# A change to a kernel

A Trainium2 kernel in raw Bass. Each change is traced through the code before it is run; then its result is given, and at the end why.

## The inputs

The reference program's inputs, by name, type and shape:

~~~text
x: float32 [64, 32, 256]
itok_B_0_7: int32 [64]
fside_8xS_0: float32 [8, 32]
itok_B_0_15: int32 [64]
L0_cond_weights: float32 [8, 32, 32]
L0_ffn_U: float32 [8, 256, 64]
L0_ffn_V: float32 [8, 64, 256]
L0_ffn_W1: float32 [256, 256]
L0_ffn_b1: float32 [256]
L0_ffn_W2: float32 [256, 8]
L0_ffn_b2: float32 [8]
L1_cond_W: float32 [16, 256, 256]
L1_cond_b: float32 [16, 256]
L1_ffn_gate_w: float32 [64, 256]
L1_ffn_w_gate: float32 [64, 176, 256]
L1_ffn_w_up: float32 [64, 176, 256]
L1_ffn_w_down: float32 [64, 256, 176]
L1_ffn_sh_gate: float32 [352, 256]
L1_ffn_sh_up: float32 [352, 256]
L1_ffn_sh_down: float32 [256, 352]
~~~

## The kernel

This version passes the check below. Parts that the changes do not touch are left out, as marked.

~~~python
from contextlib import ExitStack
import concourse.bass as bass
from concourse import mybir
F32 = mybir.dt.float32
BF16 = mybir.dt.bfloat16
I32 = mybir.dt.int32
U32 = mybir.dt.uint32
ALU = mybir.AluOpType
ACT = mybir.ActivationFunctionType
AX = mybir.AxisListType
P = 128
B, S, D = 64, 32, 256
N = B * S
NS0, NS1 = 8, 16
K0, R0 = 8, 64
E, TOPK, F, FS = 64, 6, 176, 352
CAP = 2 * ((N * TOPK + E - 1) // E)
DC = D // P
G = 4
GT = N // G
TG = GT // P
TT = N // P
BG = B // G
BT = P // S
KR = K0 * R0
KC = KR // P
TJ = CAP // P
NROWS = N + TJ * P
SPACED = CAP + 1
SLOTS = E * SPACED
RW = 272
TOK, WGT, EID = D, D + 1, D + 1 + TOPK
QP = 32
K3 = 3 * QP
SR = 8
FR, FT = P, F - P
CU = 64
WROW = DC * (FR + CU + FT + FR) + D
SCH = [(0, P), (P, P), (2 * P, FS - 2 * P)]
UE = 4
UL = 16
LOOPS = E // UL - 1
EI = 8
SIZES = [P, 3 * P // 2, 2 * P, 5 * P // 2, CAP]
TWO, THREE = SIZES.index(P), SIZES.index(2 * P)
SIZE, LANDED, GATHERED = range(3)
assert TJ * P == CAP and G * GT == N
def program(nc, x, xT, idq0, idb0, idb1, w0, fs0, W1, b1, W2, b2, VT, UT, cW, cb, gT, wblk, wdt, sgu, sd, out):
    ctx = ExitStack()
    with ctx:
        def sb(name, shape, dt=F32):
            return ctx.enter_context(nc.sbuf_tensor(name, shape, dt))
        def sem(name):
            return ctx.enter_context(nc.semaphore(name))
        slots_d = nc.dram_tensor("slot_rows", [SLOTS, RW], F32).ap()
        acc = [nc.dram_tensor(f"acc{j}", [NROWS, D], F32).ap() for j in range(2)]
        ident = sb("ident", [P, P])
# ... lines 58 to 61 left out
        iota64 = sb("iota64", [P, E])
        e_off = sb("e_off", [P, E])
        pcol = sb("pcol", [P, 1])
        iota_i = sb("iota_i", [P, E], I32)
        e_off_i = sb("e_off_i", [P, E], I32)
        pcol_i = sb("pcol_i", [P, 1], I32)
        tokid = sb("tokid", [P, TT], I32)
        zrow = sb("zrow", [P, D])
        i_q0 = sb("i_q0", [P, TT], I32)
        f_q0 = sb("f_q0", [P, TT])
        i_b0 = sb("i_b0", [K3, B], I32)
        i_b1 = sb("i_b1", [K3, B], I32)
        f_b0 = sb("f_b0", [K3, B])
        f_b1 = sb("f_b1", [K3, B])
        pm = sb("pm", [K3, 1])
# ... lines 77 to 99 left out
        base = sb("base", [P, TT, D])
# ... lines 101 to 122 left out
        OH = sb("OH", [P, TOPK, TG * E])
        M = sb("M", [P, TG * E], BF16)
# ... lines 125 to 131 left out
        wall = hs[:, 0, 0:NS0 * S].rearrange("p (n s) -> p n s", s=S)
        gath0 = sil[:, 0, 0:TT * S].rearrange("p (t s) -> p t s", s=S)
        wb2 = sb("wb2", [P, 2, WROW])
        wt4 = sb("wt4", [P, UE, D])
        wb = [wb2[:, 0, :], wb2[:, 1, :]] + [t[:, :, :].rearrange("p k n -> p (k n)")[:, 0:WROW] for t in (h0T, hT)]
        wt = [wt4[:, i, :] for i in range(UE)]
        facts = sb("facts", [P, 3, E], I32)
        tiles_f = sb("tiles_f", [P, E])
        seen = sb("seen", [P, E])
        fl = sb("fl", [P, E])
        onesf = sb("onesf", [P, E])
        last_wait = sb("last_wait", [P, 2], I32)
        more = sb("more", [P, len(SIZES) - 1, E])
        sids = sb("sids", [P, SR, TJ], I32)
        wcol = sb("wcol", [P, SR, TJ])
        wk = sb("wk", [P, TJ, TOPK])
        cw_flat = cw[:, :, :, :].rearrange("p s k n -> p (s k n)")
        xg = cw_flat[:, 0:UE * TJ * RW].rearrange("p (u j d) -> p u j d", j=TJ, d=RW)
        xgT2 = sb("xgT2", [P, 2, DC, CAP])
        xgT = [xgT2[:, 0, :, :], xgT2[:, 1, :, :]] + [t[:, 0:DC * CAP].rearrange("p (k n) -> p k n", n=CAP) for t in (
            x_g[:, :, :].rearrange("p t d -> p (t d)"), xT_g[:, :, :].rearrange("p k n -> p (k n)"))]
        sg = sb("sg", [P, 2, CAP])
        blank = xgT2[:, :, :, :].rearrange("p b k n -> p (b k n)")[:, 0:TJ * RW].rearrange("p (j c) -> p j c", c=RW)
        hh = sb("hh", [P, 2, 2, CAP])
        yo = [t[:, b * TJ * D:(b + 1) * TJ * D].rearrange("p (j d) -> p j d", d=D)
              for t in (sil[:, :, :].rearrange("p c n -> p (c n)"), OH[:, :, :].rearrange("p k n -> p (k n)")) for b in range(2)]
        yin = [cw_flat[:, h * TT * D:(h + 1) * TT * D].rearrange("p (t d) -> p t d", d=D) for h in (1, 0)]
        assert UE * TJ * RW <= TT * D
        bank = [ctx.enter_context(nc.psum_tensor(f"bank{i}", [P, 512], F32)) for i in range(8)]
        bankb = bank[1][:, :].bitcast(BF16)
        COND = [6, 7, 2, 3]
        GUB = [4, 0, 2]
        def gcol(b, k, lo, n):
            o = k * (FR + CU + FT + FR) + lo
            return wb[b][:, o:o + n]
        def g_first(b, k): return gcol(b, k, 0, FR)
        def rest(b, k): return gcol(b, k, FR, CU + FT)
        def u_first(b, k): return gcol(b, k, FR + CU + FT, FR)
        def down_first(b): return wb[b][:, WROW - D:WROW]
        s_tick = sem("tick")
        s_const = sem("consts_made")
        s_dve0 = sem("dve_setup")
        s_ids = sem("ids_loaded")
        s_wall = sem("mix_weights_loaded")
        s_w = sem("layer_weights_loaded")
        s_ws = sem("shared_weights_loaded")
        s_init = sem("slot_tokens_initialised")
        s_x = sem("x_loaded")
        s_xT = sem("xT_loaded")
        s_mix = sem("mixed_in_psum")
        s_h0 = sem("h0_ready")
        s_hp = sem("hidden_in_psum")
        s_h = sem("hidden_ready")
# ... lines 185 to 230 left out
        s_xg = [sem(f"expert_rows_loaded{i}") for i in range(UE)]
        s_xp = sem("tokensT_in_psum")
        s_xs = sem("tokensT_ready_scalar")
        s_xv = sem("tokensT_ready_vector")
# ... lines 235 to 237 left out
        s_dp = sem("down_in_psum")
        s_ys = sem("rows_ready_scalar")
        s_yv = sem("rows_ready_vector")
        s_acc = [sem(f"rows_added{j}") for j in range(2)]
        s_yin = [[sem(f"sums{j}_loaded{q}") for q in range(G)] for j in range(2)]
        s_wz = sem("short_weights_padded")
        s_fin = sem("output_ready")
        s_out = sem("output_stored")
        def by_tiles(eng, size, work):
            with eng.If(size > THREE):
                work(3)
            with eng.Else():
                with eng.If(size > TWO):
                    work(2)
                with eng.Else():
                    work(1)
        def notes(eng, shift=1):
            known = {}
            def get(what, e, u):
                if (what, u) not in known:
                    known[what, u] = eng.value_load(facts[0:1, what, bass.ds(e, 1)], min_val=0, max_val=16 * (TJ * E + TJ))
                return known[what, u]
            def start(e, u):
                if u == (LOOPS * UL + shift if isinstance(e, int) else shift):
                    known.clear()
            return get, start
        def all_steps(eng, step, shift=1):
            for e in range(shift):
                step(e, e, first=True)
            with eng.Fori(0, LOOPS) as i:
                for u in range(shift, UL + shift):
                    step(i * UL + u, u)
            for e in range(LOOPS * UL + shift, E):
                step(e, e)
# ... lines 272 to 274 left out
        def _(sp):
            sp.dma_start(i_q0[:, :], idq0).then_inc(s_ids, 16)
            sp.dma_start(i_b0[:, :], idb0.to_broadcast([K3, B])).then_inc(s_ids, 16)
            sp.dma_start(i_b1[:, :], idb1.to_broadcast([K3, B])).then_inc(s_ids, 16)
            for q in range(BT):
                sp.dma_start(wall[q * S:(q + 1) * S], w0.rearrange("n c d -> c n d")).then_inc(s_wall, 16)
# ... lines 281 to 284 left out
            sp.dma_start(W2s[:, :, :], W2.rearrange("(k p) n -> p k n", p=P)).then_inc(s_w, 16)
            sp.dma_start(b2s[:, :], b2.rearrange("(a n) -> a n", a=1).to_broadcast([P, K0])).then_inc(s_w, 16)
            sp.dma_start(VTs[:, :, :], VT.rearrange("(k p) n -> p k n", p=P)).then_inc(s_w, 16)
            sp.dma_start(xT_g[:, :, :], xT[:, 0:GT].rearrange("(k p) n -> p k n", p=P)).then_inc(s_xT, 16)
# ... lines 289 to 291 left out
            def cond_weights(g, t):
                for q in range(BT):
                    m = t * BT + q
                    which = sp.value_load(i_b1[0:1, g * BG + m:g * BG + m + 1], min_val=0, max_val=NS1 - 1)
                    sp.dma_start(cw[:, m, :, :], cW[bass.ds(which, 1), :, :].rearrange("a (k p) n -> p (a k) n", p=P)).then_inc(s_cw[t], 16)
            sp.wait_ge(s_ids, 48)
            for t in range(TG):
                cond_weights(0, t)
            sp.dma_start(sgus[:, :, :, :], sgu.rearrange("(k p) a n -> p k a n", p=P)).then_inc(s_ws, 16)
            for c, (lo, n) in enumerate(SCH):
                sp.dma_start(sds[0:n, c, :], sd[lo:lo + n, :]).then_inc(s_ws, 16)
            def weights(e, b):
                sp.dma_start(wb[b], wblk[bass.ds(e, 1), :, :].rearrange("a p n -> p (a n)")).then_inc(s_wb[b], 16)
                sp.dma_start(wt[b][0:FT], wdt[bass.ds(e, 1), :, :].rearrange("a p n -> p (a n)")).then_inc(s_wb[b], 16)
            for g in range(G - 1):
                sp.wait_ge(s_mix, 2 * g + 2)
# ... lines 308 to 313 left out
            sp.wait_ge(s_wz, 1)
            weights(0, 0)
            weights(1, 1)
            sp.wait_ge(s_up, DC * G)
            weights(2, 2)
            weights(3, 3)
            sp.wait_ge(s_flags, 1)
            for q in range(2):
                sp.wait_ge(s_scat[q], 16 * TOPK * TG * G // 2)
            get, start = notes(sp, 0)
            def loads(e, u):
                def load(j):
                    sp.dma_start(xg[:, u % UE, j, :], slots_d[bass.ds(e * SPACED + j * P, P), :]).then_inc(s_xg[u % UE], 16)
                size = get(SIZE, e, u)
                load(0)
                with sp.If(size > TWO):
                    load(1)
                    with sp.If(size > THREE):
                        load(2)
            def rows_free(e):
                sp.wait_ge(s_xp, 2 * e + 2)
                sp.wait_ge(s_ids2, 2 * e + 2)
                sp.sem_inc(s_tick, 1)
            for e in range(UE):
                loads(e, e)
# ... lines 339 to 341 left out
            def step(e, u):
                start(e, u)
                if not (isinstance(e, int) and e >= E - UE):
                    sp.wait_ge(s_dp, 2 * e + 2)
                    sp.sem_inc(s_tick, 1)
                    weights(e + UE, u % UE)
                if not (isinstance(e, int) and e >= E - UE - 3):
                    rows_free(e + 3)
                    loads(e + UE + 3, u + UE + 3)
            all_steps(sp, step, 0)
            for j in range(2):
                sp.wait_ge(s_land, LAND0 + E + 1 + j)
                for q in range(G):
                    sp.dma_start(yin[j][:, q * TG:(q + 1) * TG, :], acc[j][q * GT:(q + 1) * GT, :].rearrange("(t p) d -> p t d", p=P))\
                      .then_inc(s_yin[j][q], 16)
            for q in range(G):
                sp.wait_ge(s_fin, q + 1)
                sp.dma_start(out[q * GT:(q + 1) * GT, :].rearrange("(t p) d -> p t d", p=P), base[:, q * TG:(q + 1) * TG, :]).then_inc(s_out, 16)
            sp.wait_ge(s_out, 16 * G)
        @block.gpsimd
        def _(pool):
            pool.sem_inc(s_land, LAND0)
            pool.memset(ident[:, :], 0.0)
            pool.memset(tri[:, :], 1.0)
            pool.memset(sel[:, :], 1.0)
            pool.memset(onesb[:, :], 1.0)
            pool.memset(blank[:, :, :], 0.0)
            pool.iota(e_off_i[:, :], [[SPACED, E]], base=0, channel_multiplier=0)
            pool.iota(iota_i[:, :], [[1, E]], base=0, channel_multiplier=0)
            pool.memset(onesf[:, :], 1.0)
            pool.iota(pcol_i[:, :], [[0, 1]], base=0, channel_multiplier=1)
            pool.iota(tokid[:, :], [[P, TT]], base=0, channel_multiplier=1).then_inc(s_const, 1)
            pool.wait_ge(s_const, 1)
            pool.affine_select(out=ident[:, :], in_=ident[:, :], compare_op=ALU.not_equal, fill=1.0, base=0,
                               pattern=[[-1, P]], channel_multiplier=1)
            pool.affine_select(out=tri[:, :], in_=tri[:, :], compare_op=ALU.is_gt, fill=0.0, base=0,
                               pattern=[[1, P]], channel_multiplier=-1).then_inc(s_const, 1)
            selv = sel[:, :].rearrange("p (k r) -> p k r", r=R0)
            pool.affine_select(out=selv, in_=selv, compare_op=ALU.is_ge, fill=0.0, base=0,
                               pattern=[[-3, K0], [0, R0]], channel_multiplier=1)
            pool.iota(blank[:, :, TOK].bitcast(I32), [[1, TJ]], base=N, channel_multiplier=TJ).then_inc(s_const, 1)
            pool.wait_ge(s_const, 3)
            pool.affine_select(out=selv, in_=selv, compare_op=ALU.is_ge, fill=0.0, base=2,
                               pattern=[[3, K0], [0, R0]], channel_multiplier=-1)
            pool.tensor_copy(identb[:, :], ident[:, :]).then_inc(s_const, 1)
            pool.wait_ge(s_fs3, 1)
            for lo, hi in ((0, BG), (BG, B)):
                pool.tensor_tensor(bias0[:, lo:hi, :], f_b0[:, lo:hi].unsqueeze(2).to_broadcast([K3, hi - lo, S]),
                                   fs3[:, :].unsqueeze(1).to_broadcast([K3, hi - lo, S]), ALU.mult).then_inc(s_bias0, 1)
            pool.memset(zrow[:, :], 0.0).then_inc(s_const, 1)
            pool.memset(wt4[:, :, :], 0.0).then_inc(s_wz, 1)
            pool.memset(hh[:, :, :, :], 0.0).then_inc(s_hz, 1)
            pool.wait_ge(s_x1, 2)
            pool.wait_ge(s_const, 5)
            for j in range(2):
                pool.dma_start(acc[j].rearrange("(p r) d -> p r d", p=P),
                               zrow[:, :].unsqueeze(1).to_broadcast([P, NROWS // P, D])).then_inc(s_acc[j], 16)
            pool.wait_ge(s_init, 16 * E // EI)
            for g in range(G):
                if g:
                    pool.wait_ge(s_scat[(g - 1) % 2], ((g - 1) // 2 + 1) * 16 * TOPK * TG)
                pool.wait_ge(s_pair, g + 1)
                for t in range(TG):
                    for k in range(TOPK):
                        pool.indirect_dma_start(slots_d, bass.IndirectOffsetOnAxis(sli[:, g % 2, k, t:t + 1], 0),
                                                ctok[:, g % 2, t, :], None, bounds_check=SLOTS - 1, oob_is_err=False)\
                            .then_inc(s_scat[g % 2], 16)
            pool.wait_ge(s_flags, 1)
            get, start = notes(pool, 0)
            def scatters(e, u):
                def scatter(j):
                    pool.indirect_dma_start(acc[u % 2], bass.IndirectOffsetOnAxis(sids[:, u % SR, j:j + 1], 0),
                                            yo[u % UE][:, j, :], None, compute_op=ALU.add).then_inc(s_acc[u % 2], 16)
                size, landed = get(SIZE, e, u), get(LANDED, e, u)
                pool.wait_ge(s_acc[u % 2], landed)
                pool.sem_inc(s_land, 1)
                pool.wait_ge(s_ys, 2 * e + 2)
                pool.sem_inc(s_tick, 1)
                scatter(0)
                pool.wait_ge(s_ys, 2 * e + 3)
                pool.wait_ge(s_yv, e + 2)
                pool.sem_inc(s_tick, 1)
                with pool.If(size > TWO):
                    scatter(1)
                    with pool.If(size > THREE):
                        scatter(2)
            def step(e, u):
                start(e, u)
                scatters(e, u)
            all_steps(pool, step, 0)
            landed = [pool.value_load(last_wait[0:1, j:j + 1], min_val=1, max_val=16 * (TJ * E + TJ)) for j in range(2)]
            for j in range(2):
                pool.wait_ge(s_acc[j], landed[j])
                pool.sem_inc(s_land, 1)
        @block.scalar
        def _(act):
            act.sem_inc(s_ys, 1)
            def hidden(g):
                act.wait_ge(s_mix, 2 * g + 1)
                act.activation(h0T[:, 0, :], bank[0][:, :], ACT.Copy).then_inc(s_h0, 1)
                for c in range(DC):
                    act.wait_ge(s_hp, 2 * g + 1 + c)
                    act.activation(hT[:, c, :], bank[2 + c][:, :], ACT.Relu, bias=b1s[:, c:c + 1]).then_inc(s_h, 1)
            def group(g):
                act.wait_ge(s_e, g + 1)
                act.activation(alp[:, :, :], lg[:, :, :], ACT.Exp).then_inc(s_eo, 1)
                act.wait_ge(s_aTp, g + 1)
                act.activation(alT[:, :], bankb[0:3 * K0, 0:GT], ACT.Copy).then_inc(s_aT, 1)
                for c in range(KC):
                    act.wait_ge(s_sp, KC * g + c + 1)
                    if c >= 2:
                        act.wait_ge(s_z, KC * g + c - 1)
                    act.activation(spread[:, c % 2, :], bank[2 + c % 2][:, :], ACT.Copy).then_inc(s_spr, 1)
                for h in range(2):
                    act.wait_ge(s_x1p, 2 * g + h + 1)
                    act.activation(base[:, g * TG + 2 * h:g * TG + 2 * h + 2, :],
                                   bank[4 + h][:, :].rearrange("p (t d) -> p t d", d=D), ACT.Copy).then_inc(s_base, 1)
                if g >= 2:
                    act.wait_ge(s_scat[g % 2], (g // 2) * 16 * TOPK * TG)
                for t in (0, 2):
                    act.wait_ge(s_cp, TG * g + t + 1)
                    act.activation(ctok[:, g % 2, t, 0:D], bank[COND[t]][:, 0:D], ACT.Copy).then_inc(s_cta, 1)
                act.wait_ge(s_cTp, 2 * g + 1)
                act.activation(cTs[:, g, :, 0:2 * P], bank[0][:, :].rearrange("p (k n) -> p k n", n=2 * P), ACT.Copy).then_inc(s_cTa, 1)
                act.wait_ge(s_m8, g + 1)
                act.activation(Lm[:, :, :], Lm[:, :, :], ACT.Exp).then_inc(s_m8e, 1)
                act.activation(v8m[:, :, :], v8m[:, :, :], ACT.Exp).then_inc(s_m8e, 1)
                if g < G - 1:
                    hidden(g + 1)
            hidden(0)
            act.wait_ge(s_const, 3)
            for e in range(0, E, EI):
                act.dma_start(slots_d.rearrange("(e q) c -> e q c", q=SPACED)[e:e + EI, 0:CAP, :].rearrange("e (p j) c -> p e (j c)", p=P, j=TJ),
                              blank[:, :, :].rearrange("p j c -> p (j c)").unsqueeze(1).to_broadcast([P, EI, TJ * RW])).then_inc(s_init, 16)
            for g in range(G):
                group(g)
            for g in range(G):
                for c, (lo, n) in enumerate(SCH):
                    act.wait_ge(s_sh, len(SCH) * g + c + 1)
                    if g:
                        act.wait_ge(s_hs, len(SCH) * (g - 1) + c + 1)
                    act.activation(sil[0:n, c, :], bank[GUB[c]][0:n, :], ACT.Silu).then_inc(s_sil, 1)
            def tokens(e, u):
                act.wait_ge(s_xp, 2 * e + 1)
                act.activation(xgT[u % UE][:, 0, :], bank[0][:, 0:CAP], ACT.Copy).then_inc(s_xs, 1)
            def step(e, u, first=False):
                act.wait_ge(s_gu, 3 * e + 1)
                act.activation(sg[:, 0, :], bank[2][:, 0:CAP], ACT.Silu).then_inc(s_sg, 1)
                act.wait_ge(s_gu, 3 * e + 2)
                act.activation(sg[0:FT, 1, :], bank[4][0:FT, 0:CAP], ACT.Silu).then_inc(s_sg, 1)
                if not first:
                    rows_out(e - 1, u - 1)
                if not (isinstance(e, int) and e >= E - 2):
                    tokens(e + 2, u + 2)
            def rows_out(e, u):
                act.wait_ge(s_ids2, 2 * e + 2)
                act.wait_ge(s_land, LAND0 + e - 1)
                for j in range(2):
                    act.wait_ge(s_dp, 2 * e + 1 + j)
                    act.activation(yo[u % UE][:, j, :], bank[5 + j][:, 0:D], ACT.Copy, scale=wcol[:, u % SR, j:j + 1]).then_inc(s_ys, 1)
            tokens(0, 0)
            tokens(1, 1)
# ... lines 504 to 506 left out
        def _(dve):
            v = nc.vector
            links = [0]
            def link(ins):
                links[0] += 1
                ins.then_inc(s_v, 1)
                dve.wait_ge(s_v, links[0])
            def mixed(g):
                dve.wait_ge(s_mix, 2 * g + 2)
                v.tensor_copy(h0T[:, 1, :], bank[1][:, :]).then_inc(s_h0, 1)
# ... lines 517 to 522 left out
            v.memset(bd[:, :, :], 0.0)
            dve.wait_ge(s_const, 1)
            v.tensor_copy(iota64[:, :], iota_i[:, :])
            v.tensor_copy(e_off[:, :], e_off_i[:, :])
# ... lines 527 to 562 left out
            def shared_hidden(g, c):
                n = SCH[c][1]
                dve.wait_ge(s_sil, len(SCH) * g + c + 1)
                v.tensor_tensor(hs[0:n, c, :], sil[0:n, c, :], bank[GUB[c] + 1][0:n, :], ALU.mult).then_inc(s_hs, 1)
            def shared_add(g):
                for h in range(2):
                    dve.wait_ge(s_sdp, 2 * g + h + 1)
                    rows2 = base[:, g * TG + 2 * h:g * TG + 2 * h + 2, :]
                    v.tensor_tensor(rows2, rows2, bank[7 - h][:, :].rearrange("p (t d) -> p t d", d=D), ALU.add).then_inc(s_sb, 1)
            def slots_of_choices(g):
                link(v.tensor_tensor(sc[:, :], sc[:, :], sa[:, :], ALU.add))
                link(v.tensor_tensor(OH[:, :, :], OH[:, :, :], sc[:, :].unsqueeze(1).to_broadcast([P, TOPK, TG * E]), ALU.mult))
                link(v.reduce_sum(slf[:, :, :], OH[:, :, :].rearrange("p k (t e) -> p k t e", e=E), AX.X))
                v.tensor_copy(sli[:, g % 2, :, :], slf[:, :, :]).then_inc(s_pair, 1)
            def group(g):
# ... lines 578 to 598 left out
                for c in range(DC):
                    dve.wait_ge(s_up, DC * g + c + 1)
                    v.tensor_tensor(x1T[:, c, :], xT_g[:, c, :], bank[c][:, :], ALU.add).then_inc(s_x1, 1)
                if g:
                    slots_of_choices(g - 1)
# ... lines 604 to 616 left out
                v.tensor_tensor(Lm[:, :, :], Ls[:, :, :], v8[:, :, 0:1].to_broadcast([P, TG, E]), ALU.subtract)
                v.tensor_tensor(v8m[:, :, :], v8[:, :, :], v8[:, :, 0:1].to_broadcast([P, TG, 8]), ALU.subtract).then_inc(s_m8, 1)
                for t in range(TG):
                    last = v.max_index(i8[:, t, :], v8[:, t, :], Ls[:, t, :])
# ... lines 621 to 652 left out
                dve.wait_ge(s_rk, g + 1)
                v.tensor_scalar(sa[:, :], bank[6][:, TG * E:2 * TG * E], float(CAP), float(SLOTS), ALU.is_ge, ALU.mult)
                v.tensor_tensor(sc[:, :].rearrange("p (t e) -> p t e", e=E), bank[6][:, TG * E:2 * TG * E].rearrange("p (t e) -> p t e", e=E),
                                e_off[:, :].unsqueeze(1).to_broadcast([P, TG, E]), ALU.add).then_inc(s_rkr, 1)
                if last_group:
                    for i, n in enumerate(SIZES[:-1]):
                        last = v.tensor_scalar(more[:, i, :], bank[6][:, 0:E], n + 0.5, None, ALU.is_ge)
                    last.then_inc(s_fl, 1)
                dve.wait_ge(s_rkr, g + 1)
                if last_group:
                    slots_of_choices(g)
            for g in range(G):
                group(g)
            steps = [0]
            def flink(ins):
                steps[0] += 1
                ins.then_inc(s_fl, 1)
                dve.wait_ge(s_fl, steps[0])
            steps[0] = 1
            dve.wait_ge(s_fl, 1)
            with nc.allow_low_precision(reason="counts up to 4 are exact"):
                v.reduce_sum(facts[:, SIZE, :], more[:, :, :].rearrange("p i e -> p e i"), AX.X)
            flink(v.tensor_tensor(tiles_f[:, :], more[:, SIZES.index(P), :], more[:, SIZES.index(2 * P), :], ALU.add))
            flink(v.tensor_scalar(tiles_f[:, :], tiles_f[:, :], 1.0, None, ALU.add))
            for u in range(2):
                last = v.tensor_tensor_scan(seen[:, u:E:2], onesf[:, 0:E:2], tiles_f[:, u:E:2], 0.0, ALU.mult, ALU.add)
            flink(last)
            flink(v.tensor_tensor(fl[:, :], seen[:, :], tiles_f[:, :], ALU.subtract))
            v.tensor_scalar(facts[:, LANDED, :], fl[:, :], 16.0, 16.0, ALU.mult, ALU.add)
            flink(v.tensor_scalar(last_wait[:, :], seen[:, E - 2:E], 16.0, 16.0, ALU.mult, ALU.add))
            for u in range(UE):
                last = v.tensor_tensor_scan(seen[:, u:E:UE], onesf[:, 0:E:UE], tiles_f[:, u:E:UE], 0.0, ALU.mult, ALU.add)
            flink(last)
            v.tensor_scalar(facts[:, GATHERED, :], seen[:, :], 16.0, None, ALU.mult).then_inc(s_flags, 1)
            dve.wait_ge(s_base, 2 * G)
            shared_add(0)
# ... lines 689 to 692 left out
            def tokens(e, u):
                dve.wait_ge(s_xp, 2 * e + 2)
                v.tensor_copy(xgT[u % UE][:, 1, :], bank[1][:, 0:CAP]).then_inc(s_xv, 1)
            def slots(e, u):
                if not (isinstance(e, int) and e < SR):
                    dve.wait_ge(s_land, LAND0 + e - 6)
                    dve.sem_inc(s_tick, 1)
                v.tensor_copy(sids[:, u % SR, :], xg[:, u % UE, :, TOK].bitcast(I32)).then_inc(s_ids2, 1)
                if u:
                    dve.wait_ge(s_ids2, 2 * e + 1)
                    dve.sem_inc(s_tick, 1)
                v.scalar_tensor_tensor(wk[:, :, :], xg[:, u % UE, :, EID:EID + TOPK], iota64[:, bass.ds(e, 1)],
                                       xg[:, u % UE, :, WGT:WGT + TOPK], ALU.is_equal, ALU.mult).then_inc(s_wk, 1)
                dve.wait_ge(s_wk, e + 1)
                dve.sem_inc(s_tick, 1)
                v.reduce_sum(wcol[:, u % SR, :], wk[:, :, :], AX.X).then_inc(s_ids2, 1)
            def rows_out(e, u):
                dve.wait_ge(s_ids2, 2 * e + 2)
                dve.wait_ge(s_land, LAND0 + e - 1)
                dve.wait_ge(s_dp, 2 * e + 2)
                v.tensor_scalar(yo[u % UE][:, 2, :], bank[7][:, 0:D], wcol[:, u % SR, 2:3], None, ALU.mult).then_inc(s_yv, 1)
            def step(e, u, first=False):
                dve.wait_ge(s_gu, 3 * e + 2)
                dve.wait_ge(s_sg, 2 * e + 2)
                v.tensor_tensor(hh[0:FT, u % 2, 1, :], sg[0:FT, 1, :], bank[4][CU:CU + FT, 0:CAP], ALU.mult).then_inc(s_hh, 1)
                dve.wait_ge(s_gu, 3 * e + 3)
                v.tensor_tensor(hh[:, u % 2, 0, :], sg[:, 0, :], bank[3][:, 0:CAP], ALU.mult).then_inc(s_hh, 1)
                if not first:
                    rows_out(e - 1, u - 1)
                if not (isinstance(e, int) and e >= E - 2):
                    tokens(e + 2, u + 2)
                    slots(e + 2, u + 2)
# ... lines 725 to 731 left out
            for j in range(2):
                for q in range(G):
# ... lines 734 to 736 left out
                    part = base[:, q * TG:(q + 1) * TG, :]
                    v.tensor_tensor(part, part, yin[j][:, q * TG:(q + 1) * TG, :], ALU.add).then_inc(s_fin if j else s_cv, 1)
        @block.tensor
        def _(pe):
            mm, tr = nc.tensor.matmul, nc.tensor.transpose
            pe.wait_ge(s_dve0, 1)
            pe.wait_ge(s_bias0, 1)
            pe.wait_ge(s_const, 4)
            def vx(o):
                for c in range(DC):
                    last = mm(bank[4 + o][:, :], VTs[:, c, o * P:(o + 1) * P], h0T[:, c, :], start=c == 0, stop=c == DC - 1)
                last.then_inc(s_vx, 1)
# ... lines 749 to 765 left out
            def group(g):
# ... lines 767 to 783 left out
                def spread_alpha(c):
                    if c >= 2:
                        pe.wait_ge(s_spr, KC * g + c - 1)
                    mm(bank[2 + c % 2][:, :], sel[:, c * P:(c + 1) * P], alT[:, :], start=True, stop=True).then_inc(s_sp, 1)
                for c in range(3):
                    spread_alpha(c)
# ... lines 790 to 804 left out
                def cond(t):
                    o = bank[COND[t]]
                    pe.wait_ge(s_cw[t], 16 * BT * (g + 1))
                    mm(o[:, 0:D], ohb[:, g * BG + t * BT:g * BG + (t + 1) * BT, :].rearrange("p b s -> p (b s)"), cb3[:, :],
                       start=True, stop=False)
                    for c in range(DC):
                        for q in range(BT):
                            m = t * BT + q
                            last = mm(o[q * S:(q + 1) * S, 0:D], x1T[:, c, m * S:(m + 1) * S], cw[:, m, c, :],
                                      start=False, stop=c == DC - 1, tile_position=(0, q * S))
                    last.then_inc(s_cp, 1)
                def condT(t):
                    pe.wait_ge(s_ctv if t % 2 else s_cta, 2 * g + t // 2 + 1)
                    for c in range(DC):
                        last = tr(bank[t // 2][:, c * 2 * P + (t % 2) * P:c * 2 * P + (t % 2 + 1) * P], ctok[:, g % 2, t, c * P:(c + 1) * P], ident[:, :])
                    if t % 2:
                        last.then_inc(s_cTp, 1)
                def router(t):
                    pe.wait_ge(s_cTv if t >= 2 else s_cTa, g + 1)
                    for c in range(DC):
                        last = mm(bank[6][:, t * E:(t + 1) * E], cTs[:, g, c, t * P:(t + 1) * P], gTs[:, c, :], start=c == 0, stop=c == DC - 1)
                    if t == TG - 1:
                        last.then_inc(s_rp, 1)
# ... lines 828 to 856 left out
            def shared_chunk(g, s_):
                lo, n = SCH[s_]
                if g == 0:
                    if s_ == 0:
                        pe.wait_ge(s_ws, 16 * (1 + len(SCH)))
                else:
                    pe.wait_ge(s_hs, len(SCH) * (g - 1) + s_ + 1)
                for a in range(2):
                    for c in range(DC):
                        last = mm(bank[GUB[s_] + a][0:n, :], sgus[:, c, a, lo:lo + n], cTs[:, g, c, :],
                                  start=c == 0, stop=c == DC - 1)
                last.then_inc(s_sh, 1)
            def shared_down(g):
                pe.wait_ge(s_hs, len(SCH) * (g + 1))
                for t in range(TG):
                    if t % 2 == 0 and g:
                        pe.wait_ge(s_sb, 2 * (g - 1) + t // 2 + 1)
                    if t == 2 and g == 0:
                        pe.wait_ge(s_fl, 1)
                    for s_, (lo, n) in enumerate(SCH):
                        last = mm(bank[7 - t // 2][:, (t % 2) * D:(t % 2 + 1) * D], hs[0:n, s_, t * P:(t + 1) * P], sds[0:n, s_, :],
                                  start=s_ == 0, stop=s_ == len(SCH) - 1)
                    if t % 2:
                        last.then_inc(s_sdp, 1)
# ... lines 881 to 886 left out
            for g in range(1, G):
                shared_chunk(g, 1)
                shared_chunk(g, 2)
                if g < G - 1:
                    shared_chunk(g + 1, 0)
                shared_down(g)
            get, start = notes(pe)
            def tokens(e, u):
                def work(tiles):
                    pe.wait_ge(s_xg[u % UE], gathered)
                    if u:
                        pe.wait_ge(s_xs, e)
                        pe.wait_ge(s_xv, e)
                    for c in range(DC):
                        for j in range(tiles):
                            last = tr(bank[c][:, j * P:(j + 1) * P], xg[:, u % UE, j, c * P:(c + 1) * P], ident[:, :])
                        last.then_inc(s_xp, 1)
                gathered = get(GATHERED, e, u)
                by_tiles(pe, get(SIZE, e, u), work)
            def step(e, u, first=False):
                b = u % UE
                def gate_up(n):
                    pe.wait_ge(s_wb[b], (32 // UE) * (e - b + UE))
                    if isinstance(e, int) and e == E - 1:
                        pe.wait_ge(s_xs, e + 1)
                        pe.wait_ge(s_xv, e + 1)
                    if not first:
                        pe.wait_ge(s_hh, 2 * e)
                    for o, w, m in ((2, g_first, FR), (4, rest, CU + FT), (3, u_first, FR)):
                        for c in range(DC):
                            ins = mm(bank[o][0:m, 0:n], w(b, c), xgT[u % UE][:, c, 0:n], start=c == 0, stop=c == DC - 1)
                        ins.then_inc(s_gu, 1)
                start(e, u)
                by_rows(get(SIZE, e, u), gate_up)
                if not first:
                    down(e - 1, u - 1)
                if not (isinstance(e, int) and e >= E - 2):
                    tokens(e + 2, u + 2)
            def down(e, u):
                def work(tiles):
                    if u == E - 1:
                        pe.wait_ge(s_hh, 2 * e + 2)
                    pe.wait_ge(s_ys, 2 * e + 1)
                    pe.wait_ge(s_yv, e + 1)
                    for j in (0, 2, 1)[:1 if tiles == 1 else 3]:
                        if j < tiles:
                            o = bank[5 + j][:, 0:D]
                            mm(o, hh[:, u % 2, 0, j * P:(j + 1) * P], down_first(u % UE), start=True, stop=False)
                            last = mm(o, hh[:, u % 2, 1, j * P:(j + 1) * P], wt[u % UE], start=False, stop=True)
                        if j != 2:
                            last.then_inc(s_dp, 2 if tiles == 1 else 1)
                by_tiles(pe, get(SIZE, e, u), work)
            def by_rows(size, work, lo=0, hi=len(SIZES)):
                if hi - lo == 1:
                    work(SIZES[lo])
                    return
                mid = (lo + hi) // 2
                with pe.If(size > mid - 1):
                    by_rows(size, work, mid, hi)
                with pe.Else():
                    by_rows(size, work, lo, mid)
            pe.wait_ge(s_flags, 1)
            pe.sem_inc(s_tick, 1)
            tokens(0, 0)
            tokens(1, 1)
            pe.wait_ge(s_sb, 2 * G)
            all_steps(pe, step)
            down(E - 1, E - 1)
IN = ["x", "xT", "idq0", "idb0", "idb1", "w0", "fs0", "W1", "b1", "W2", "b2", "VT", "UT", "cW", "cb", "gT", "wblk", "wdt", "sgu", "sd"]
def kernel(x, itok_B_0_7, fside_8xS_0, itok_B_0_15, L0_cond_weights, L0_ffn_U, L0_ffn_V, L0_ffn_W1, L0_ffn_b1,
# ... lines 957 to 963 left out
    def packed(w_gate, w_up, w_down):
        g = np.asarray(w_gate).transpose(0, 2, 1).reshape(E, DC, P, F).transpose(0, 2, 1, 3)
        u = np.asarray(w_up).transpose(0, 2, 1).reshape(E, DC, P, F).transpose(0, 2, 1, 3)
        gap = np.zeros((E, P, DC, CU - FT), g.dtype)
        gu = np.concatenate([g, gap, u[..., FR:], u[..., :FR]], axis=3).reshape(E, P, WROW - D)
        d = np.asarray(w_down).transpose(0, 2, 1)
        return np.concatenate([gu, d[:, :FR]], axis=2), d[:, FR:]
# ... lines 971 to 987 left out
    for name in IN:
        a = np.ascontiguousarray(arrays[name])
        arrays[name] = a
        aps.append(nc.dram_tensor(f"in_{name}", a.shape, mybir.dt.from_np(a.dtype), kind="ExternalInput").ap())
    out = nc.dram_tensor("out_y", (N, D), F32, kind="ExternalOutput").ap()
# ... lines 993 to 996 left out
~~~

## The check

Each version is built for the chip and then run in the instruction-level simulator with its race detector on. The run must end, and the outputs must be finite and agree with the reference within bounds. A version can fail by a data race, a semaphore race, a deadlock, NaN or inf, wrong values, a read of memory that it has not written, or a refusal by the build. The simulator fills memory that was never written with NaN and refuses most reads of bytes that still belong to an earlier tile.

## Change 1, to the kernel above

~~~diff
--- before.py
+++ after.py
@@ -26,7 +26,8 @@
 KC = KR // P
 TJ = CAP // P
 NROWS = N + TJ * P
-SPACED = CAP + 1
+H = P // 2
+SPACED = CAP + H
 SLOTS = E * SPACED
 RW = 272
 TOK, WGT, EID = D, D + 1, D + 1 + TOPK
@@ -38,12 +39,11 @@
 WROW = DC * (FR + CU + FT + FR) + D
 SCH = [(0, P), (P, P), (2 * P, FS - 2 * P)]
 UE = 4
-UL = 16
+UL = 8
 LOOPS = E // UL - 1
-EI = 8
-SIZES = [P, 3 * P // 2, 2 * P, 5 * P // 2, CAP]
-TWO, THREE = SIZES.index(P), SIZES.index(2 * P)
-SIZE, LANDED, GATHERED = range(3)
+AHEAD = 1
+SIZES = [n * H for n in range(1, CAP // H + 1)]
+SIZE, LANDED, GATHERED, UNUSED = range(4)
 assert TJ * P == CAP and G * GT == N
 def program(nc, x, xT, idq0, idb0, idb1, w0, fs0, W1, b1, W2, b2, VT, UT, cW, cb, gT, wblk, wdt, sgu, sd, out):
     ctx = ExitStack()
@@ -67,6 +67,7 @@
         pcol_i = sb("pcol_i", [P, 1], I32)
         tokid = sb("tokid", [P, TT], I32)
         zrow = sb("zrow", [P, D])
+        blank = sb("blank", [H, RW])
         i_q0 = sb("i_q0", [P, TT], I32)
         f_q0 = sb("f_q0", [P, TT])
         i_b0 = sb("i_b0", [K3, B], I32)
@@ -135,7 +136,8 @@
         wt4 = sb("wt4", [P, UE, D])
         wb = [wb2[:, 0, :], wb2[:, 1, :]] + [t[:, :, :].rearrange("p k n -> p (k n)")[:, 0:WROW] for t in (h0T, hT)]
         wt = [wt4[:, i, :] for i in range(UE)]
-        facts = sb("facts", [P, 3, E], I32)
+        facts = sb("facts", [P, 4, E], I32)
+        unused = sb("unused", [P, E])
         tiles_f = sb("tiles_f", [P, E])
         seen = sb("seen", [P, E])
         fl = sb("fl", [P, E])
@@ -151,7 +153,6 @@
         xgT = [xgT2[:, 0, :, :], xgT2[:, 1, :, :]] + [t[:, 0:DC * CAP].rearrange("p (k n) -> p k n", n=CAP) for t in (
             x_g[:, :, :].rearrange("p t d -> p (t d)"), xT_g[:, :, :].rearrange("p k n -> p (k n)"))]
         sg = sb("sg", [P, 2, CAP])
-        blank = xgT2[:, :, :, :].rearrange("p b k n -> p (b k n)")[:, 0:TJ * RW].rearrange("p (j c) -> p j c", c=RW)
         hh = sb("hh", [P, 2, 2, CAP])
         yo = [t[:, b * TJ * D:(b + 1) * TJ * D].rearrange("p (j d) -> p j d", d=D)
               for t in (sil[:, :, :].rearrange("p c n -> p (c n)"), OH[:, :, :].rearrange("p k n -> p (k n)")) for b in range(2)]
@@ -175,7 +176,7 @@
         s_wall = sem("mix_weights_loaded")
         s_w = sem("layer_weights_loaded")
         s_ws = sem("shared_weights_loaded")
-        s_init = sem("slot_tokens_initialised")
+        s_unused = [sem(f"unused_slots_filled{i}") for i in range(SR)]
         s_x = sem("x_loaded")
         s_xT = sem("xT_loaded")
         s_mix = sem("mixed_in_psum")
@@ -243,19 +244,22 @@
         s_wz = sem("short_weights_padded")
         s_fin = sem("output_ready")
         s_out = sem("output_stored")
-        def by_tiles(eng, size, work):
-            with eng.If(size > THREE):
-                work(3)
+        def by_rows(eng, size, work, lo=0, hi=len(SIZES)):
+            if hi - lo == 1:
+                work(SIZES[lo])
+                return
+            mid = (lo + hi) // 2
+            with eng.If(size > mid - 1):
+                by_rows(eng, size, work, mid, hi)
             with eng.Else():
-                with eng.If(size > TWO):
-                    work(2)
-                with eng.Else():
-                    work(1)
+                by_rows(eng, size, work, lo, mid)
+        def parts(n):
+            return [(j, min(P, n - j * P)) for j in range((n + P - 1) // P)]
         def notes(eng, shift=1):
             known = {}
             def get(what, e, u):
                 if (what, u) not in known:
-                    known[what, u] = eng.value_load(facts[0:1, what, bass.ds(e, 1)], min_val=0, max_val=16 * (TJ * E + TJ))
+                    known[what, u] = eng.value_load(facts[0:1, what, bass.ds(e, 1)], min_val=0, max_val=SLOTS - H if what == UNUSED else 16 * (TJ * E + TJ))
                 return known[what, u]
             def start(e, u):
                 if u == (LOOPS * UL + shift if isinstance(e, int) else shift):
@@ -317,19 +321,23 @@
             sp.wait_ge(s_up, DC * G)
             weights(2, 2)
             weights(3, 3)
+            sp.wait_ge(s_const, 3)
             sp.wait_ge(s_flags, 1)
+            get, start = notes(sp, 0)
+            def fill(e, u):
+                sp.dma_start(slots_d[bass.ds(get(UNUSED, e, u), H), :], blank[:, :]).then_inc(s_unused[u % SR], 16)
+            for e in range(UE + 3 + AHEAD):
+                fill(e, e)
             for q in range(2):
                 sp.wait_ge(s_scat[q], 16 * TOPK * TG * G // 2)
-            get, start = notes(sp, 0)
             def loads(e, u):
-                def load(j):
-                    sp.dma_start(xg[:, u % UE, j, :], slots_d[bass.ds(e * SPACED + j * P, P), :]).then_inc(s_xg[u % UE], 16)
+                def load(n):
+                    for j, rows in parts(n):
+                        sp.dma_start(xg[0:rows, u % UE, j, :], slots_d[bass.ds(e * SPACED + j * P, rows), :]).then_inc(s_xg[u % UE], 16)
                 size = get(SIZE, e, u)
-                load(0)
-                with sp.If(size > TWO):
-                    load(1)
-                    with sp.If(size > THREE):
-                        load(2)
+                sp.wait_ge(s_unused[u % SR], (16 // SR) * (e - u % SR + SR))
+                sp.sem_inc(s_tick, 1)
+                by_rows(sp, size, load)
             def rows_free(e):
                 sp.wait_ge(s_xp, 2 * e + 2)
                 sp.wait_ge(s_ids2, 2 * e + 2)
@@ -346,6 +354,8 @@
                     sp.sem_inc(s_tick, 1)
                     weights(e + UE, u % UE)
                 if not (isinstance(e, int) and e >= E - UE - 3):
+                    if not (isinstance(e, int) and e >= E - UE - 3 - AHEAD):
+                        fill(e + UE + 3 + AHEAD, u + UE + 3 + AHEAD)
                     rows_free(e + 3)
                     loads(e + UE + 3, u + UE + 3)
             all_steps(sp, step, 0)
@@ -365,7 +375,7 @@
             pool.memset(tri[:, :], 1.0)
             pool.memset(sel[:, :], 1.0)
             pool.memset(onesb[:, :], 1.0)
-            pool.memset(blank[:, :, :], 0.0)
+            pool.memset(blank[:, :], 0.0)
             pool.iota(e_off_i[:, :], [[SPACED, E]], base=0, channel_multiplier=0)
             pool.iota(iota_i[:, :], [[1, E]], base=0, channel_multiplier=0)
             pool.memset(onesf[:, :], 1.0)
@@ -379,7 +389,7 @@
             selv = sel[:, :].rearrange("p (k r) -> p k r", r=R0)
             pool.affine_select(out=selv, in_=selv, compare_op=ALU.is_ge, fill=0.0, base=0,
                                pattern=[[-3, K0], [0, R0]], channel_multiplier=1)
-            pool.iota(blank[:, :, TOK].bitcast(I32), [[1, TJ]], base=N, channel_multiplier=TJ).then_inc(s_const, 1)
+            pool.iota(blank[:, TOK:TOK + 1].bitcast(I32), [[0, 1]], base=N, channel_multiplier=1).then_inc(s_const, 1)
             pool.wait_ge(s_const, 3)
             pool.affine_select(out=selv, in_=selv, compare_op=ALU.is_ge, fill=0.0, base=2,
                                pattern=[[3, K0], [0, R0]], channel_multiplier=-1)
@@ -396,7 +406,6 @@
             for j in range(2):
                 pool.dma_start(acc[j].rearrange("(p r) d -> p r d", p=P),
                                zrow[:, :].unsqueeze(1).to_broadcast([P, NROWS // P, D])).then_inc(s_acc[j], 16)
-            pool.wait_ge(s_init, 16 * E // EI)
             for g in range(G):
                 if g:
                     pool.wait_ge(s_scat[(g - 1) % 2], ((g - 1) // 2 + 1) * 16 * TOPK * TG)
@@ -409,22 +418,20 @@
             pool.wait_ge(s_flags, 1)
             get, start = notes(pool, 0)
             def scatters(e, u):
-                def scatter(j):
-                    pool.indirect_dma_start(acc[u % 2], bass.IndirectOffsetOnAxis(sids[:, u % SR, j:j + 1], 0),
-                                            yo[u % UE][:, j, :], None, compute_op=ALU.add).then_inc(s_acc[u % 2], 16)
+                def scatter(n):
+                    for j, rows in parts(n):
+                        if j == 1:
+                            pool.wait_ge(s_ys, 2 * e + 3)
+                            pool.wait_ge(s_yv, e + 2)
+                            pool.sem_inc(s_tick, 1)
+                        pool.indirect_dma_start(acc[u % 2], bass.IndirectOffsetOnAxis(sids[0:rows, u % SR, j:j + 1], 0),
+                                                yo[u % UE][0:rows, j, :], None, compute_op=ALU.add).then_inc(s_acc[u % 2], 16)
                 size, landed = get(SIZE, e, u), get(LANDED, e, u)
                 pool.wait_ge(s_acc[u % 2], landed)
                 pool.sem_inc(s_land, 1)
                 pool.wait_ge(s_ys, 2 * e + 2)
                 pool.sem_inc(s_tick, 1)
-                scatter(0)
-                pool.wait_ge(s_ys, 2 * e + 3)
-                pool.wait_ge(s_yv, e + 2)
-                pool.sem_inc(s_tick, 1)
-                with pool.If(size > TWO):
-                    scatter(1)
-                    with pool.If(size > THREE):
-                        scatter(2)
+                by_rows(pool, size, scatter)
             def step(e, u):
                 start(e, u)
                 scatters(e, u)
@@ -469,10 +476,6 @@
                 if g < G - 1:
                     hidden(g + 1)
             hidden(0)
-            act.wait_ge(s_const, 3)
-            for e in range(0, E, EI):
-                act.dma_start(slots_d.rearrange("(e q) c -> e q c", q=SPACED)[e:e + EI, 0:CAP, :].rearrange("e (p j) c -> p e (j c)", p=P, j=TJ),
-                              blank[:, :, :].rearrange("p j c -> p (j c)").unsqueeze(1).to_broadcast([P, EI, TJ * RW])).then_inc(s_init, 16)
             for g in range(G):
                 group(g)
             for g in range(G):
@@ -656,7 +659,8 @@
                                 e_off[:, :].unsqueeze(1).to_broadcast([P, TG, E]), ALU.add).then_inc(s_rkr, 1)
                 if last_group:
                     for i, n in enumerate(SIZES[:-1]):
-                        last = v.tensor_scalar(more[:, i, :], bank[6][:, 0:E], n + 0.5, None, ALU.is_ge)
+                        v.tensor_scalar(more[:, i, :], bank[6][:, 0:E], n + 0.5, None, ALU.is_ge)
+                    last = v.tensor_scalar(unused[:, :], bank[6][:, 0:E], float(CAP), None, ALU.min)
                     last.then_inc(s_fl, 1)
                 dve.wait_ge(s_rkr, g + 1)
                 if last_group:
@@ -672,6 +676,7 @@
             dve.wait_ge(s_fl, 1)
             with nc.allow_low_precision(reason="counts up to 4 are exact"):
                 v.reduce_sum(facts[:, SIZE, :], more[:, :, :].rearrange("p i e -> p e i"), AX.X)
+            v.tensor_tensor(facts[:, UNUSED, :], unused[:, :], e_off[:, :], ALU.add)
             flink(v.tensor_tensor(tiles_f[:, :], more[:, SIZES.index(P), :], more[:, SIZES.index(2 * P), :], ALU.add))
             flink(v.tensor_scalar(tiles_f[:, :], tiles_f[:, :], 1.0, None, ALU.add))
             for u in range(2):
@@ -892,17 +897,19 @@
                 shared_down(g)
             get, start = notes(pe)
             def tokens(e, u):
-                def work(tiles):
-                    pe.wait_ge(s_xg[u % UE], gathered)
-                    if u:
-                        pe.wait_ge(s_xs, e)
-                        pe.wait_ge(s_xv, e)
+                def work(n):
                     for c in range(DC):
-                        for j in range(tiles):
-                            last = tr(bank[c][:, j * P:(j + 1) * P], xg[:, u % UE, j, c * P:(c + 1) * P], ident[:, :])
+                        for j, rows in parts(n):
+                            last = tr(bank[c][:, j * P:j * P + rows], xg[0:rows, u % UE, j, c * P:(c + 1) * P], ident[0:rows, 0:rows])
                         last.then_inc(s_xp, 1)
                 gathered = get(GATHERED, e, u)
-                by_tiles(pe, get(SIZE, e, u), work)
+                size = get(SIZE, e, u)
+                pe.wait_ge(s_xg[u % UE], gathered)
+                if u:
+                    pe.wait_ge(s_xs, e)
+                    pe.wait_ge(s_xv, e)
+                pe.sem_inc(s_tick, 1)
+                by_rows(pe, size, work)
             def step(e, u, first=False):
                 b = u % UE
                 def gate_up(n):
@@ -917,34 +924,25 @@
                             ins = mm(bank[o][0:m, 0:n], w(b, c), xgT[u % UE][:, c, 0:n], start=c == 0, stop=c == DC - 1)
                         ins.then_inc(s_gu, 1)
                 start(e, u)
-                by_rows(get(SIZE, e, u), gate_up)
+                by_rows(pe, get(SIZE, e, u), gate_up)
                 if not first:
                     down(e - 1, u - 1)
                 if not (isinstance(e, int) and e >= E - 2):
                     tokens(e + 2, u + 2)
             def down(e, u):
-                def work(tiles):
+                def work(n):
                     if u == E - 1:
                         pe.wait_ge(s_hh, 2 * e + 2)
                     pe.wait_ge(s_ys, 2 * e + 1)
                     pe.wait_ge(s_yv, e + 1)
-                    for j in (0, 2, 1)[:1 if tiles == 1 else 3]:
-                        if j < tiles:
-                            o = bank[5 + j][:, 0:D]
-                            mm(o, hh[:, u % 2, 0, j * P:(j + 1) * P], down_first(u % UE), start=True, stop=False)
-                            last = mm(o, hh[:, u % 2, 1, j * P:(j + 1) * P], wt[u % UE], start=False, stop=True)
+                    order = [parts(n)[i] for i in (0, 2, 1) if i < len(parts(n))]
+                    for j, rows in order:
+                        o = bank[5 + j][0:rows, 0:D]
+                        mm(o, hh[:, u % 2, 0, j * P:j * P + rows], down_first(u % UE), start=True, stop=False)
+                        last = mm(o, hh[:, u % 2, 1, j * P:j * P + rows], wt[u % UE], start=False, stop=True)
                         if j != 2:
-                            last.then_inc(s_dp, 2 if tiles == 1 else 1)
-                by_tiles(pe, get(SIZE, e, u), work)
-            def by_rows(size, work, lo=0, hi=len(SIZES)):
-                if hi - lo == 1:
-                    work(SIZES[lo])
-                    return
-                mid = (lo + hi) // 2
-                with pe.If(size > mid - 1):
-                    by_rows(size, work, mid, hi)
-                with pe.Else():
-                    by_rows(size, work, lo, mid)
+                            last.then_inc(s_dp, 2 if len(order) == 1 else 1)
+                by_rows(pe, get(SIZE, e, u), work)
             pe.wait_ge(s_flags, 1)
             pe.sem_inc(s_tick, 1)
             tokens(0, 0)
~~~

### Trace

1. Hunks in order.
- Constants: H=64, SPACED 385 to 448, SLOTS=64·448=28672, UL 8, LOOPS 7, SIZES=[64,128,192,256,320,384], new UNUSED index and AHEAD=1.
- Buffers: `blank` [64,272] becomes its own tensor, no longer a view of `xgT2`; `facts` gets a fourth row; `unused` [P,64] is new; `more` grows to 5 rows.
- Semaphores: `s_init` goes, eight `s_unused` arrive.
- `by_tiles` becomes a shared `by_rows` plus `parts`; `value_load` gets a bound for UNUSED.
- SP: `fill` writes 64 blank rows at a register address in `slots_d`; `loads` takes partial tiles.
- Pool: `blank` memset and iota change, the `s_init` wait goes, `scatters` takes partial rows and waits for tile 1 only if there is one.
- ACT: initial fill of `slots_d` removed.
- DVE: `unused` read from bank 6, `facts[:, UNUSED, :]` written.
- PE: `tokens` and `down` use partial tiles on banks 0, 1 and 5 to 7.

2. Arithmetic: CAP=2·192=384, TJ=3. `more[:, i]` is count ≥ SIZES[i]+0.5, so SIZE is an index 0 to 5. `by_rows` splits 0..6 at mid 3 with `size > 2`, then at 1 or 4, and so on; each leaf gets `SIZES[size]`. `tiles_f` uses rows index(128)=1 and index(256)=3, plus 1: counts 64, 129, 257 give 1, 2, 3, equal to `len(parts(n))` for 64, 192, 320. So GATHERED and LANDED, 16 per DMA, match the loads and scatters.

3. Are all loaded slot rows written? Scatters write ranks 0..count-1; fill writes min(count,384) onward, 64 rows. Count 0: size 64, rows 0..63 filled. Count 65: size 128, fill 65..128 covers to 127. Count 128: size 128, nothing blank needed. Count above 384: fill at 384..447, inside spacing 448. The largest start is 63·448+384=28608=SLOTS−H, exactly the `max_val`. Lines that place the total into bank 6 columns 0:E are left out; the passing SIZE derives from the same columns.

4. Could fill collide with scatters in flight, since it is issued after `s_flags` but before the `s_scat` waits? Chosen rank r < count lands at e·448+r; ranks ≥ CAP get SLOTS added by `float(SLOTS), ALU.is_ge, ALU.mult` and fall beyond `SLOTS - 1`. Fill begins at the count. Byte ranges are disjoint, so no common byte needs an order. The 24 scatters of one group were already concurrent on `slots_d`, separated only by their row numbers. Plain against indirect on two queues is new, but no address overlaps.

5. Fill to load order: `loads` waits `(16 // SR) * (e - u % SR + SR)` = 2·(e−u%8+8): 16 for e=0..7, 32 for e=8, 128 for e=63. The prologue issues fills 0..7; step e issues fill e+8, then loads e+7. At step 0, load 7 waits on `s_unused[7]`, whose next user, fill 15, comes at step 7. Fill 8 on `s_unused[0]` follows load 0's wait. No two fills share a semaphore in flight, which meets the Trainium skill's warning (DMA: Bandwidth & Descriptors) that two DMAs on one semaphore can satisfy a wait early. In the tail, e=56 does load 63 and no fill; fill 63 came at e=55. SP lines between the prologue loads and `step` are left out; loads 4 to 6 must stand there.

6. Cached registers: `start` clears at u=0 in the loop and at 56 in the tail. SP loop keys are UNUSED 8..15 and SIZE 7..14, each loaded in its own trip. On PE the loop u=1..8 clears at u=1; `down` at u=0 and `step` reload. UL=8 remains a multiple of UE=4 and SR=8, so `u % SR` equals e%8 in every trip.

7. Source of the fill: `blank` is memset, then iota at column 256, [64,1], base 2048, and that iota raises `s_const` to 3. SP waits `s_const` 3 before any fill. Pool alone raises it. Blank token ids are 2048..2111, below NROWS=2432, and unique within an expert, which the duplicate-index warning for accumulating scatters requires. Across experts of one parity, the LANDED wait separates them.

8. UNUSED fact: `unused` is written by the instruction carrying `s_fl` 1, after the `more` reads; PE's reuse of bank 6 waits `s_fl` 1. DVE waits it before adding `e_off`. One PSUM input, min with an immediate, is an ordinary form. 28608 is exact in fp32. The later linked DVE operations and `s_flags` follow.

9. Lost Pool wait: a one-tile expert no longer waits for `s_ys` 2e+3 and `s_yv` e+2. Does anything rely on it? `yo` tile 2 is written only by DVE. The next scatter waits `s_ys` 2e+4. `yin[1]` overlays `xg`: the last scatter waits `s_ys` 128, and ACT raised that after `s_ids2` 128 and `s_dp`, so DVE's slots and PE's transposes are over. Closed by `act.wait_ge(s_ids2, 2 * e + 2)`.

10. `sids` reuse: slots(e) comes after DVE `rows_out(e-3)`, which waits LAND0+e−4, so scatters up to e−7 have landed, e−8 included. `yo` reuse: LAND0+e−1 gives e−4 landed. Both hold without the removed wait.

11. PE: transpose of `xg[0:64]` with `ident[0:64, 0:64]` writes [128,64]; shapes agree. `down` with 64 rows writes partitions 0:64, start then accumulate in one bank, nothing interleaved between. Order is (0), (0,1) or (0,2,1), with `s_dp` 2, 1+1, 1+1. The dependent waits on 2e+1 and 2e+2 stand.

12. Stale data: ACT and DVE still read full tiles. `xg` overlays `cw`, loaded with the conditional weights; banks were written by earlier phases; `xgT` is overwritten by full 384-column copies, so losing `blank`'s memset there does not matter. Stale rows never reach a scatter: `sids[0:rows]` and `yo[...][0:rows]`. The values are finite.

13. Deadlock? Fills wait only for `s_flags`, which comes before any expert work. PE's waits merely moved ahead of the branch. No cycle appears.

14. Space grows by 1088+256+256+256 bytes per partition; the whole cannot be formed from the printed tensors.

15. Weighing: no fault found. The riskiest new access is the fill beside unfinished scatters, closed by its start at `facts[:, UNUSED, :]`, the count itself; the load is closed by the `s_unused` wait. Residual doubt concerns the detector's treatment of that pair and SBUF space. A pass is forecast.

Verdict before the run: it passes the check (chance of passing: 75 in 100).

### Result

The version passed the check. It also gave the right result on a Trainium2 chip.

## Why change 1 passed

A near version failed with a semaphore race:

~~~text
SemaphoreRace: SP (I-1131) waits for semaphore $107 unused_slots_filled >= 16, which can be met by SP (I-1020) (incremented it to 16) and also by SP (I-1118) (incremented it to 128): on hardware the wait may pass after either.
~~~

From that version to this one:

~~~diff
--- before.py
+++ after.py
@@ -177,5 +177,5 @@
         s_w = sem("layer_weights_loaded")
         s_ws = sem("shared_weights_loaded")
-        s_unused = sem("unused_slots_filled")
+        s_unused = [sem(f"unused_slots_filled{i}") for i in range(SR)]
         s_x = sem("x_loaded")
         s_xT = sem("xT_loaded")
@@ -326,5 +326,5 @@
             get, start = notes(sp, 0)
             def fill(e, u):
-                sp.dma_start(slots_d[bass.ds(get(UNUSED, e, u), H), :], blank[:, :]).then_inc(s_unused, 16)
+                sp.dma_start(slots_d[bass.ds(get(UNUSED, e, u), H), :], blank[:, :]).then_inc(s_unused[u % SR], 16)
             for e in range(UE + 3 + AHEAD):
                 fill(e, e)
@@ -336,5 +336,5 @@
                         sp.dma_start(xg[0:rows, u % UE, j, :], slots_d[bass.ds(e * SPACED + j * P, rows), :]).then_inc(s_xg[u % UE], 16)
                 size = get(SIZE, e, u)
-                sp.wait_ge(s_unused, 16 * (e + 1))
+                sp.wait_ge(s_unused[u % SR], (16 // SR) * (e - u % SR + SR))
                 sp.sem_inc(s_tick, 1)
                 by_rows(sp, size, load)
@@ -424,4 +424,5 @@
                             pool.wait_ge(s_ys, 2 * e + 3)
                             pool.wait_ge(s_yv, e + 2)
+                            pool.sem_inc(s_tick, 1)
                         pool.indirect_dma_start(acc[u % 2], bass.IndirectOffsetOnAxis(sids[0:rows, u % SR, j:j + 1], 0),
                                                 yo[u % UE][0:rows, j, :], None, compute_op=ALU.add).then_inc(s_acc[u % 2], 16)
~~~

The change replaces the one-time blanking of `slots_d` by one `fill` DMA per expert, which each `loads` must wait for. Eight fills go out before the first load: `range(UE + 3 + AHEAD)` is 8.

The near version counted all of them on one semaphore and waited `16 * (e + 1)`, 16 for expert 0. Its message says `unused_slots_filled >= 16` can be met by I-1020, which brought it to 16, and by I-1118, which brought it to 128. Eight fills of 16 make 128, so these are likely the first and the eighth fill.

The Trainium skill's DMA page gives the rule: DMAs in flight on one semaphore can fill each other's counts, so each in-flight slot needs its own. The message applies it. A load could then read rows whose fill had not landed; the near version on a chip is not run.

Here `s_unused[u % SR]` gives eight semaphores, and the wait `(16 // SR) * (e - u % SR + SR)` is 16 for experts 0 to 7, 32 for 8 and 128 for 63. Step e issues fill e+8 on the semaphore of fill e, whose load has already waited, so each semaphore has at most one fill in flight. Loads 4 to 6 stand in left-out lines. Fills and pending scatters write disjoint rows, because a fill starts at the clamped count.

The trace in hindsight. Step 5 decided it: it ran the fill and wait counts (16, 32, 128) and named the shared-semaphore hazard that the near version met.

A false step: 13 says "Fills wait only for `s_flags`". The prologue fills also stand behind `sp.wait_ge(s_const, 3)`, which step 7 names, and the loop fills behind `sp.wait_ge(s_dp, 2 * e + 2)`. Still no cycle.

Step 5 leans on the left-out prologue loads 4 to 6 and step 3 on the left-out contents of bank 6. The result settles step 15's two doubts: the detector accepts the fill beside the scatters, and SBUF space suffices.

To carry over. When a change puts several DMAs of one queue in flight and waits for them one at a time, check that each in-flight DMA has its own semaphore and that its next user is issued only after the previous count was waited for, or is otherwise ordered after the increments that make up that count.
